# A change to a kernel

A Trainium2 kernel in raw Bass. Each change is traced through the code before it is run; then its result is given, and at the end why.

## The inputs

The reference program's inputs, by name, type and shape:

~~~text
x: float32 [4096, 128]
adj: float32 [4096, 4096]
L0_gnn_W: float32 [128, 128]
L0_gnn_b: float32 [128]
L1_gnn_gat_W: float32 [3, 128, 128]
L1_gnn_gat_a: float32 [3, 256, 1]
L1_gnn_edge_Wih: float32 [384, 128]
L1_gnn_edge_Whh: float32 [384, 128]
L1_gnn_edge_bih: float32 [384]
L1_gnn_edge_bhh: float32 [384]
L1_gnn_node_Wih: float32 [384, 128]
L1_gnn_node_Whh: float32 [384, 128]
L1_gnn_node_bih: float32 [384]
L1_gnn_node_bhh: float32 [384]
L2_gnn_W: float32 [128, 128]
L2_gnn_bias: float32 [128]
L2_gnn_b: float32 [1]
L3_gnn_evals: float32 [4096]
L3_gnn_t: float32 [1]
~~~

## The kernel

This version passes the check below. Parts that the changes do not touch are left out, as marked.

~~~python
from contextlib import ExitStack, contextmanager
import concourse.bass as bass
from concourse import mybir
ALU = mybir.AluOpType
ACT = mybir.ActivationFunctionType
F32 = mybir.dt.float32
BF16 = mybir.dt.bfloat16
I32 = mybir.dt.int32
AX_X = mybir.AxisListType.X
P = 128
N = 4096
D = 128
NT = N // P
HEADS = 3
RING = 4
LN_EPS = 1e-5
ALPHA = 0.2
BIG = float(2.0**100)
CH = 1024
TPC = CH // P
# ... lines 21 to 29 left out
def wait_from(eng, sem, value):
    if not isinstance(value, int) or value > 0:
        eng.wait_ge(sem, value)
class Chain:
    def __init__(self, eng, sem):
        self.eng, self.sem, self.n = eng, sem, 0
# ... lines 36 to 39 left out
def build(nc, t_in, out, stop=99, force_signed=True):
    with ExitStack() as ctx:
        def sb(name, shape, dt=F32, c=ctx):
            return c.enter_context(nc.sbuf_tensor(name, shape, dt))
        live = []
        def sem(name):
            live.append(nc.alloc_semaphore(name=name))
            return live[-1]
# ... lines 48 to 51 left out
        ps = ctx.enter_context(nc.psum_tensor("banks", [P, 8, 512], F32))
        ident = sb("ident", [P, P])
        identb = sb("identb", [P, P], BF16)
        offdiag = sb("offdiag", [P, P])
        negdiag = sb("negdiag", [P, P])
# ... lines 57 to 113 left out
        with ExitStack() as c01:
# ... lines 115 to 119 left out
            with ExitStack() as c0:
# ... lines 121 to 123 left out
                s_id0, s_id, s_w, s_x = sem("id_memset"), sem("id_ready"), sem("w0_in"), sem("x_in")
# ... lines 125 to 128 left out
                with nc.Block() as block:
                    @block.sync
                    def _(sp):
# ... lines 132 to 137 left out
                        sp.dma_start(x[:, :].rearrange("p (t c) -> p t c", c=P), x_node).then_inc(s_x, 16)
                        def load(t, u, r):
                            wait_from(sp, s_rowused, t - RING + 1)
                            sp.dma_start(ring[u][:, :], adj[bass.ts(t, P), :]).then_inc(s_row[u], 16)
                        tiles(sp, load, RING)
                    @block.gpsimd
                    def _(pool):
                        nc.gpsimd.memset(ident[:, :], 0.0).then_inc(s_id0, 1)
                        nc.gpsimd.memset(identb[:, :], 0.0).then_inc(s_id0, 1)
                        nc.gpsimd.memset(offdiag[:, :], 1.0).then_inc(s_id0, 1)
                        nc.gpsimd.memset(negdiag[:, :], 0.0).then_inc(s_id0, 1)
# ... lines 149 to 153 left out
                    def _(pe):
                        pe.wait_ge(s_id, 4)
                        pe.wait_ge(s_x, 16)
# ... lines 157 to 181 left out
                    def _(dve):
                        dve.wait_ge(s_w, 96)
                        for q in range(NT // 4):
                            dve.wait_ge(s_h, q + 1)
                            nc.vector.tensor_tensor(
# ... lines 187 to 189 left out
                                ALU.add).then_inc(s_hev, 1)
                        def row_sum(t, u, r):
                            dve.wait_ge(s_row[u], r * 16 + 16)
                            nc.vector.tensor_reduce(rowsum[:, bass.ds(t, 1)], ring[u][:, :], AX_X,
                                                    ALU.add).then_inc(s_rowused, 1)
# ... lines 195 to 211 left out
            with nc.Block() as block:
# ... lines 213 to 236 left out
                def _(dve):
                    tmp = col[:, 0:P]
                    def residual(t, u, r):
                        dve.wait_ge(s_agg, t + 1)
                        nc.vector.tensor_tensor(tmp, ps[:, u % 2, 0:D], g[:, bass.ts(t, P)],
                                                ALU.add).then_inc(s_ev, 1)
                        dve.wait_ge(s_ev, t + 1)
                        nc.vector.scalar_tensor_tensor(out=x[:, bass.ts(t, P)], in0=tmp, scalar=rinv[:, bass.ds(t, 1)],
                                                       in1=x[:, bass.ts(t, P)], op0=ALU.mult,
                                                       op1=ALU.add).then_inc(s_c, 1)
                        dve.wait_ge(s_c, t + 1)
                        nc.vector.bn_stats(stats[:, bass.ts(t, 6)], x[:, bass.ts(t, P)]).then_inc(s_c2, 1)
# ... lines 249 to 260 left out
        def gru(src, x, base, dst, wih, whh, bias, scale, own, steps, first_act=None, after_dve=None, sync=None):
# ... lines 262 to 269 left out
            def on_pe(pe):
                def body(q):
# ... lines 272 to 279 left out
                    for k in range(4):
# ... lines 281 to 283 left out
                        nc.tensor.matmul(ps[:, 2 + k, 256:384], srcT[:, c], wih[:, 256:384], start=False, stop=True,
                                         skip_group_check=True)
# ... lines 286 to 290 left out
            def on_act(act):
                def body(q):
# ... lines 293 to 297 left out
                    nc.scalar.activation(rz3, pre3[:, :, 0:256], ACT.Tanh, scale=0.5).then_inc(s_rz, 1)
# ... lines 299 to 305 left out
            def on_dve(dve):
                def body(q):
                    dve.wait_ge(s_gate, q + 1)
                    nc.vector.tensor_tensor(pre3, ps[:, 2:6, :],
                                            bias[:, :].rearrange("p (a c) -> p a c", a=1).broadcast_to([P, 4, 512]),
                                            ALU.add).then_inc(s_pre, 1)
# ... lines 312 to 320 left out
                    nc.vector.tensor_tensor(cand3, cand3, pre3[:, :, 256:384], ALU.add).then_inc(s_nin, 1)
# ... lines 322 to 352 left out
        with ExitStack() as c1:
            hW = sb("hW", [P, NT * HEADS * D], c=c1)
            prow = sb("prow", [P, N], BF16, c=c1)
            esc = sb("esc", [P, 2 * HEADS * NT], c=c1)
            flag = sb("flag", [P, 1], I32, c=c1)
            with ExitStack() as ca:
# ... lines 359 to 421 left out
                with ExitStack() as cl:
                    R1 = 2
                    ring = [sb(f"ring1_{i}", [P, N], c=cl) for i in range(R1)]
                    pos = [sb(f"pos{i}", [P, N], BF16, c=cl) for i in range(2)]
                    neg = [sb(f"neg{i}", [P, N], BF16, c=cl) for i in range(2)]
                    raw = sb("raw", [P, NT * 2 * UC], c=cl)
                    s_blk = [sem(f"blk1_in{i}") for i in range(R1)]
                    s_dz, s_pos, s_neg, s_ns, s_pn, s_rd = [sem(f"sums_{k}") for k in (
                        "diag_cleared", "positive", "negative", "ns_psum", "pn_psum", "read")]
                    with nc.Block() as block:
# ... lines 432 to 439 left out
                        def _(dve):
                            def masks(t, u, r):
                                dve.wait_ge(s_blk[u], r * 16 + 16)
                                d = ring[u][:, bass.ts(t, P)]
                                nc.vector.tensor_tensor(d, d, offdiag[:, :], ALU.mult).then_inc(s_dz, 1)
                                dve.wait_ge(s_dz, t + 1)
# ... lines 446 to 452 left out
                        def _(pe):
                            def sums(t, u, r):
                                pe.wait_ge(s_blk[u], r * 16 + 16)
                                pe.wait_ge(s_dz, t + 1)
# ... lines 457 to 461 left out
                                for m, (mask, ready) in enumerate(((pos[u], s_pos), (neg[u], s_neg))):
                                    pe.wait_ge(ready, t + 1)
                                    for j in range(NT):
                                        last = nc.tensor.matmul(ps[:, 2 + u, m * UC:(m + 1) * UC],
                                                                mask[:, j * P:(j + 1) * P],
# ... lines 467 to 471 left out
                        def _(act):
                            def keep(t, u, r):
                                act.wait_ge(s_ns, t + 1)
                                nc.scalar.copy(ns[:, bass.ts(t, P)], ps[:, u, 0:D])
                                act.wait_ge(s_pn, t + 1)
                                nc.scalar.copy(raw[:, bass.ts(t, 2 * UC)], ps[:, 2 + u, 0:2 * UC]).then_inc(s_rd, 1)
                            tiles(act, keep, R1)
                    s_c, s_any, s_anyc, s_e, s_ec, s_row, s_wr, s_pm, s_pt, s_pe_, s_z = [sem(f"score_{k}") for k in (
                        "chain", "any", "any_sbuf", "e", "e_rows", "rowT", "written", "pcol", "ptr", "prow", "z")]
# ... lines 481 to 484 left out
                    pcol = sb("pcol", [P, N], BF16, c=cl)
                    rem = sb("rem", [P, HEADS * NT], c=cl)
                    with nc.Block() as block:
                        @block.vector
                        def _(dve):
# ... lines 490 to 494 left out
                            for m in range(2):
                                link(nc.vector.tensor_tensor(s4[:, :, m, :], r4[:, :, m, 12:18], r4[:, :, m, 6:12], ALU.add))
                                link(nc.vector.tensor_tensor(s4[:, :, m, :], s4[:, :, m, :], r4[:, :, m, 0:6], ALU.add))
                            e4 = esc[:, :].rearrange("p (s h t) -> p s h t", s=2, h=HEADS)
                            for h in range(HEADS):
                                for s in range(2):
                                    link(nc.vector.tensor_tensor(e4[:, s, h, :], s4[:, :, s, 2 * h],
                                                                 s4[:, :, 1 - s, 2 * h + 1], ALU.add))
                            link(nc.vector.tensor_scalar(sm[:, 0:192], esc[:, :], ALPHA, None, ALU.mult))
# ... lines 504 to 519 left out
                        def _(pe):
# ... lines 521 to 527 left out
                            for q in range(NT // 4):
                                if q >= 2:
                                    pe.wait_ge(s_pe_, q - 1)
                                for k in range(4):
                                    t = 4 * q + k
                                    last = nc.tensor.transpose(
                                        ps[:, q % 2, :].bitcast(BF16)[:, k * P:(k + 1) * P], pcol[:, t * P:(t + 1) * P],
                                        identb[:, :])
                                last.then_inc(s_pt, 1)
                        @block.scalar
                        def _(act):
# ... lines 539 to 545 left out
                            for q in range(NT // 4):
                                act.wait_ge(s_pt, q + 1)
                                nc.scalar.copy(prow[:, q * 512:(q + 1) * 512],
                                               ps[:, q % 2, :].bitcast(BF16)[:, 0:512]).then_inc(s_pe_, 1)
                            act.wait_ge(s_wr, 32)
                with ExitStack() as cg:
                    own = gru_buffers(cg, "edge")
                    wih, whh = sb("edge_wih", [P, 384], c=cg), sb("edge_whh", [P, 384], c=cg)
                    braw, bias = sb("edge_braw", [P, 768], c=cg), sb("edge_bias", [P, 512], c=cg)
                    s_in, s_b, s_fin, s_dn = sem("edge_in"), sem("edge_bias_ready"), sem("edge_done"), sem("edge_out")
                    pe_f, act_f, dve_f = gru(ns, x, x, ns, wih, whh, bias, diag, own, "edge")
                    with nc.Block() as block:
# ... lines 558 to 573 left out
                        def _(dve):
                            dve.wait_ge(s_in, 48)
                            gru_bias(dve, Chain(dve, s_b), braw, bias)
                            dve_f(dve)
                            nc.vector.tensor_copy(col[:, 0:1], diag[:, 0:1]).then_inc(s_fin, 1)
            if stop == 2:
                with ExitStack() as cd:
                    x = sb("dbg", [P, N], c=cd)
# ... lines 582 to 592 left out
                eng.load(found, flag[0:1, 0:1])
                with eng.If_eq(found, int(signed)):
                    yield
            SLOTS, EXPD, WGT = 6, 3, 2
            with ExitStack() as cl:
                ebc = sb("ebc", [P, HEADS * N], c=cl)
                blk = [sb(f"at{i}", [P, N], c=cl) for i in range(2)]
                row = sb("row", [P, N], c=cl)
                score = sb("score", [P, SLOTS * CH], c=cl)
# ... lines 602 to 605 stand in the diff
                mrow = [sb(f"mrow{i}", [P, HEADS * P], BF16, c=cl) for i in range(2)]
                nmax = [sb(f"nmax{i}", [P, HEADS], c=cl) for i in range(2)]
                nrem = sb("nrem", [P, HEADS], c=cl)
                mx = sb("mx", [P, HEADS * NCH], c=cl)
                den = sb("den", [P, HEADS * NT * NCH], c=cl)
                iden = sb("iden", [P, HEADS], c=cl)
                es = [sb(f"es{i}", [P, D], c=cl) for i in range(2)]
                s_ebc, s_row, s_mask, s_top, s_top1, s_nm, s_den = [sem(f"gat_{k}") for k in (
                    "ebc_in", "row_in", "mask_steps", "max", "head_max", "negmax", "den")]
                s_blk = [sem(f"gat_blk_in{i}") for i in range(2)]
                s_part, s_mcol, s_mtr, s_mrow, s_lt, s_x, s_r, s_b, s_num = [sem(f"gat_{k}") for k in (
                    "part_steps", "mcol", "mcol_T", "mrow", "maskT", "exponent", "expd", "weighted", "summed")]
                s_e, s_es = sem("gat_es_steps"), sem("gat_es")
                s_eout = [sem(f"gat_es_out{i}") for i in range(2)]
                s_id2, s_init = sem("gat_init"), sem("gat_mcol_init")
                Q = HEADS * NCH
                def blocks(eng, body, start=0):
                    for t in range(start, 2):
                        body(t, t, 2)
                    with eng.Fori(1, NT // 2 - 1) as r:
                        body(r * 2, 0, 2)
                        body(r * 2 + 1, 1, 2)
                    body(NT - 2, 0, 1)
                    body(NT - 1, 1, 0)
                with nc.Block() as block:
                    @block.sync
                    def _(sp):
                        with only_if_signed(sp, False):
                            for h in range(HEADS):
                                sp.dma_start(ebc[:, h * N:(h + 1) * N],
                                             e_dram[h:h + 1, :].broadcast_to([P, N])).then_inc(s_ebc, 16)
                            def rows(t):
                                for c in range(NCH):
                                    wait_from(sp, s_top, t * Q - NCH + c + 1)
                                    sp.dma_start(row[:, c * CH:(c + 1) * CH],
                                                 adj[bass.ts(t, P), c * CH:(c + 1) * CH]).then_inc(s_row, 16)
                            def store(t, u):
                                sp.wait_ge(s_es, t + 1)
                                sp.dma_start(sup_dram[:, bass.ts(t, P)], es[u][:, :]).then_inc(s_eout[u], 16)
                            rows(0)
                            for u in range(2):
                                sp.dma_start(blk[u][:, :], adjT[u]).then_inc(s_blk[u], 16)
                            rows(1)
                            rows(2)
                            def load(t, u, left):
                                if left:
                                    rows(t + 1)
                                sp.wait_ge(s_b, (t - 1) * Q)
                                sp.dma_start(blk[u][:, :], adjT[t]).then_inc(s_blk[u], 16)
# ... lines 655 to 661 left out
                    def _(dve):
                        with only_if_signed(dve, False):
                            def row_mask(t):
                                dve.wait_ge(s_row, (t + 1) * 16 * NCH)
                                nc.vector.tensor_scalar(row[:, :], row[:, :], 0.0, -BIG, ALU.is_equal,
                                                        ALU.mult).then_inc(s_mask, 1)
                                dve.wait_ge(s_mask, t * 2 + 1)
                                d = row[:, bass.ts(t, P)]
                                nc.vector.tensor_tensor(d, d, negdiag[:, :], ALU.add).then_inc(s_mask, 1)
                            def row_piece(t, u, k):
                                h, c = k // NCH, k % NCH
                                slot = k % SLOTS
                                nc.vector.tensor_tensor_reduce(score[:, slot * CH:(slot + 1) * CH],
                                                               row[:, c * CH:(c + 1) * CH],
                                                               ebc[:, h * N + c * CH:h * N + (c + 1) * CH], 1.0, -3.0e38,
                                                               ALU.add, ALU.max, mx[:, k:k + 1]).then_inc(s_top, 1)
# ... lines 678 to 683 left out
                                nc.vector.tensor_scalar(nmax[u][:, h:h + 1], nrem[:, h:h + 1], -BIG / 2, -1.0, ALU.max,
                                                        ALU.mult).then_inc(s_nm, 1)
                            def slot_free(t, k):
                                wait_from(dve, s_den, t * Q + k + 1 - SLOTS)
                            def max_parts(t, u):
# ... lines 689 to 692 left out
                                for k in range(PARTS):
                                    s0 = PARTS + k
                                    part = mcol[:, s0:s0 + 2 * (P + KROWS) + 1:P + KROWS]
# ... lines 696 to 698 left out
                                        break
                                    n += 1
                                    ins.then_inc(s_part, 1)
                                    dve.wait_ge(s_part, t * 4 + n)
                                    n += 1
# ... lines 704 to 719 stand in the diff
                                                        ALU.mult).then_inc(s_b, 1)
                            def combine(t, u):
                                dve.wait_ge(s_den, (t + 1) * Q)
                                wait_from(dve, s_es, t)
                                nc.vector.tensor_reduce(iden[:, :], den[:, bass.ds(t * Q, Q)]
                                                        .rearrange("p (h c) -> p h c", c=NCH), AX_X,
                                                        ALU.add).then_inc(s_e, 1)
                                dve.wait_ge(s_e, t * 5 + 1)
                                nc.vector.tensor_scalar(iden[:, :], iden[:, :], 1e-30, float(HEADS),
                                                        ALU.max, ALU.mult).then_inc(s_e, 1)
# ... lines 730 to 735 left out
                                for h in range(HEADS):
                                    a = ps[:, 4 + u, h * D:(h + 1) * D]
                                    if h == 0:
                                        ins = nc.vector.tensor_scalar(es[u][:, :], a, iden[:, 0:1], None, ALU.mult)
                                    else:
                                        ins = nc.vector.scalar_tensor_tensor(out=es[u][:, :], in0=a,
                                                                             scalar=iden[:, h:h + 1], in1=es[u][:, :],
                                                                             op0=ALU.mult, op1=ALU.add)
                                    if h < HEADS - 1:
                                        ins.then_inc(s_e, 1)
                                        dve.wait_ge(s_e, t * 5 + 4 + h)
                                    else:
                                        ins.then_inc(s_es, 1)
                            nc.vector.memset(mcol[:, :], 0.0).then_inc(s_id2, 1)
                            dve.wait_ge(s_id2, 1)
                            for h in range(HEADS):
                                for k in range(PARTS):
                                    at = h * P + h * KROWS + k
                                    last = nc.vector.memset(mcol[:, at:at + 1], 1.0)
                            last.then_inc(s_init, 1)
                            dve.wait_ge(s_init, 1)
                            dve.wait_ge(s_ebc, 16 * HEADS)
                            for t in range(2):
                                row_mask(t)
                                dve.wait_ge(s_mask, t * 2 + 2)
                                for k in range(Q):
# ... lines 762 to 768 stand in the diff
                                    for k in pieces:
                                        slot_free(t + 2, k)
                                    if q == 1 and left == 2:
                                        dve.wait_ge(s_mask, (t + 2) * 2 + 2)
                                    weigh(t, u, q)
                                    if q == 0 and not (isinstance(t, int) and t == 0):
                                        combine(t - 1, 1 - u)
                                    if q == 0 and left == 2:
                                        row_mask(t + 2)
# ... lines 778 to 784 stand in the diff
                                    combine(t, u)
                            blocks(dve, body)
                    @block.tensor
                    def _(pe):
                        with only_if_signed(pe, False):
                            def exponents(t, u, q):
# ... lines 791 to 801 stand in the diff
                                        j = c * TPC + b * 4 + k
                                        last = nc.tensor.matmul(ps[:, bank, k * P:(k + 1) * P], prow[:, j * P:(j + 1) * P],
                                                                mrow[u][:, h * P:(h + 1) * P], start=False, stop=True,
                                                                skip_group_check=True)
                                last.then_inc(s_x, 1)
                            def weighted_sum(t, u, q):
                                h, c = q // NCH, q % NCH
                                pe.wait_ge(s_b, t * Q + q + 1)
                                if q == 0:
                                    wait_from(pe, s_es, t - 1)
                                for k in range(TPC):
                                    j = c * TPC + k
                                    last = nc.tensor.matmul(ps[:, 4 + u, h * D:(h + 1) * D],
                                                            wgt[q % WGT][:, k * P:(k + 1) * P],
# ... lines 816 to 818 left out
                            def turn_max(t):
                                pe.wait_ge(s_mcol, t + 1)
                                wait_from(pe, s_mrow, t)
                                for h in range(HEADS):
                                    last = nc.tensor.transpose(ps[:, 6, :].bitcast(BF16)[:, h * P:(h + 1) * P],
                                                               mcol[:, h * P:(h + 1) * P], identb[:, :])
# ... lines 825 to 829 left out
                            def body(t, u, left):
                                for q in range(Q):
                                    if q + 2 < Q:
                                        exponents(t, u, q + 2)
                                    elif left:
                                        exponents(t + 1, 1 - u, q + 2 - Q)
                                    weighted_sum(t, u, q)
                                    if q == 3 and left:
                                        turn_max(t + 1)
                            blocks(pe, body)
                    @block.scalar
                    def _(act):
                        with only_if_signed(act, False):
                            def row_sum(t, u, k):
                                slot = k % SLOTS
                                act.wait_ge(s_nm, t * HEADS + k // NCH + 1)
                                piece = score[:, slot * CH:(slot + 1) * CH]
                                nc.scalar.activation(piece, piece, ACT.Exp, bias=nmax[u][:, k // NCH:k // NCH + 1],
                                                     accum_out=den[:, bass.ds(t * Q + k, 1)]).then_inc(s_den, 1)
                            def max_row(t, u):
                                act.wait_ge(s_mtr, t + 1)
                                nc.scalar.copy(mrow[u][:, :], ps[:, 6, :].bitcast(BF16)[:, 0:HEADS * P]).then_inc(s_mrow, 1)
                            def body(t, u, left):
                                for q in range(Q):
                                    act.wait_ge(s_x, t * Q + q + 1)
                                    wait_from(act, s_b, t * Q + q + 1 - EXPD)
                                    nc.scalar.activation(expd[q % EXPD][:, :], ps[:, 2 * (q % 2):2 * (q % 2) + 2, :]
                                                         .rearrange("p a c -> p (a c)"), ACT.Exp).then_inc(s_r, 1)
                                    if q < NCH:
                                        if left and not (isinstance(t, int) and t == 0):
                                            row_sum(t + 1, 1 - u, q + Q - NCH)
                                    elif left == 2:
                                        row_sum(t + 2, u, q - NCH)
                                    if q == 4 and left:
                                        max_row(t + 1, 1 - u)
                            for t in range(2):
                                for k in range(Q):
                                    row_sum(t, t, k)
                                if t == 0:
                                    max_row(0, 0)
                            blocks(act, body)
            with ExitStack() as cl:
                blk, row, pb, qb, score, wgt = [sb(f"signed_{k}", [P, N], c=cl) for k in (
                    "blk", "row", "p_row", "q_row", "score", "wgt")]
                dcol = sb("signed_dcol", [P, HEADS * NT], c=cl)
                ones = sb("signed_ones", [P, P], c=cl)
                mdiag = sb("signed_mdiag", [P, P], c=cl)
                nmax, den, iden = [sb(f"signed_{k}", [P, 1], c=cl) for k in ("nmax", "den", "iden")]
                es = sb("signed_es", [P, D], c=cl)
                s_adj, s_sc, s_v0, s_v, s_nm, s_dg, s_mb, s_den, s_w, s_ex, s_wt, s_num, s_es, s_out = [
                    sem(f"signed_{k}") for k in (
                        "adj_in", "scores_in", "constants", "steps", "negmax", "max_diag", "max_row",
                        "den", "exponent", "expd", "weighted", "summed", "es", "es_out")]
# ... lines 883 to 890 left out
                with nc.Block() as block:
                    @block.sync
                    def _(sp):
                        def load(t):
                            wait_from(sp, s_wt, t * HEADS)
                            sp.dma_start(row[:, :], adj[bass.ts(t, P), :]).then_inc(s_adj, 16)
                            sp.dma_start(blk[:, :], adjT[t]).then_inc(s_adj, 16)
                            for h in range(HEADS):
                                wait_from(sp, s_w, t * HEADS + h)
                                sp.dma_start(pb[:, :], e_dram[h:h + 1, :].broadcast_to([P, N])).then_inc(s_sc, 16)
                                sp.dma_start(qb[:, :], e_dram[HEADS + h:HEADS + h + 1, :]
                                             .broadcast_to([P, N])).then_inc(s_sc, 16)
                        each_tile(sp, load)
                    @block.tensor
                    def _(pe):
                        def body(t):
                            for h in range(HEADS):
# ... lines 908 to 911 left out
                                for j in range(NT):
                                    last = nc.tensor.matmul(ps[:, 1, 0:D], wgt[:, j * P:(j + 1) * P],
# ... lines 914 to 918 left out
                    def _(act):
                        def body(t):
                            for h in range(HEADS):
                                act.wait_ge(s_nm, t * HEADS + h + 1)
                                nc.scalar.activation(wgt[:, :], score[:, :], ACT.Exp, bias=nmax[:, 0:1],
# ... lines 924 to 927 left out
                            act.dma_start(sup_dram[:, bass.ts(t, P)], es[:, :]).then_inc(s_out, 16)
                        each_tile(act, body, lambda: act.wait_ge(s_out, NT * 16))
                    @block.vector
                    def _(dve):
                        def body(t):
# ... lines 933 to 938 left out
                            for m in (row, blk):
                                d = m[:, bass.ts(t, P)]
                                link(nc.vector.tensor_tensor(d, d, offdiag[:, :], ALU.mult))
                            s3, b3 = [m[:, :].rearrange("p (j i) -> p j i", i=P) for m in (score, blk)]
                            for h in range(HEADS):
                                dve.wait_ge(s_sc, (t * HEADS + h) * 32 + 32)
                                link(nc.vector.tensor_tensor(pb[:, :], pb[:, :], qb[:, :], ALU.subtract))
                                link(nc.vector.scalar_tensor_tensor(out=score[:, :], in0=row[:, :], scalar=0.0,
                                                                    in1=pb[:, :], op0=ALU.is_gt, op1=ALU.mult))
                                link(nc.vector.tensor_tensor(score[:, :], score[:, :], qb[:, :], ALU.add))
                                link(nc.vector.tensor_scalar(qb[:, :], row[:, :], 0.0, -BIG, ALU.is_equal, ALU.mult))
                                link(nc.vector.tensor_tensor(score[:, :], score[:, :], qb[:, :], ALU.add))
                                link(nc.vector.tensor_reduce(nmax[:, :], score[:, :], AX_X, ALU.max))
                                nc.vector.tensor_scalar(nmax[:, :], nmax[:, :], -BIG / 2, -1.0, ALU.max,
                                                        ALU.mult).then_inc(s_nm, 1)
                                dve.wait_ge(s_nm, t * HEADS + h + 1)
                                nc.vector.tensor_scalar(mdiag[:, :], ident[:, :], nmax[:, 0:1], None,
                                                        ALU.mult).then_inc(s_dg, 1)
# ... lines 957 to 959 left out
                                link(nc.vector.scalar_tensor_tensor(out=s3, in0=b3, scalar=0.0,
                                                                    in1=dj.broadcast_to([P, NT, P]), op0=ALU.is_gt,
                                                                    op1=ALU.mult))
                                link(nc.vector.tensor_tensor(s3, s3, qj.broadcast_to([P, NT, P]), ALU.add))
                                dve.wait_ge(s_mb, t * HEADS + h + 1)
                                link(nc.vector.tensor_tensor(s3, s3, ps[:, 0, 0:P].rearrange("p (a i) -> p a i", a=1)
                                                             .broadcast_to([P, NT, P]), ALU.add))
                                link(nc.vector.tensor_scalar(qb[:, :], blk[:, :], 0.0, -BIG, ALU.is_equal, ALU.mult))
                                nc.vector.tensor_tensor(score[:, :], score[:, :], qb[:, :], ALU.add).then_inc(s_w, 1)
                                dve.wait_ge(s_ex, t * HEADS + h + 1)
                                nc.vector.tensor_tensor(wgt[:, :], score[:, :], blk[:, :], ALU.mult).then_inc(s_wt, 1)
                                link(nc.vector.tensor_scalar(iden[:, :], den[:, :], 1e-30, float(HEADS), ALU.max,
                                                             ALU.mult))
                                link(nc.vector.reciprocal(iden[:, :], iden[:, :]))
                                dve.wait_ge(s_num, t * HEADS + h + 1)
                                if h == 0:
                                    wait_from(dve, s_out, t * 16)
                                    link(nc.vector.tensor_scalar(es[:, :], ps[:, 1, 0:D], iden[:, 0:1], None, ALU.mult))
                                    continue
                                ins = nc.vector.scalar_tensor_tensor(out=es[:, :], in0=ps[:, 1, 0:D],
                                                                     scalar=iden[:, 0:1], in1=es[:, :],
                                                                     op0=ALU.mult, op1=ALU.add)
# ... lines 982 to 991 left out
        with ExitStack() as c2:
            x = sb("x2", [P, N], c=c2)
            with ExitStack() as cg:
                x1, es, edge = [sb(f"node_{k}", [P, N], c=cg) for k in ("x1", "support", "edge")]
                own = gru_buffers(cg, "node")
                wih, whh = sb("node_wih", [P, 384], c=cg), sb("node_whh", [P, 384], c=cg)
                braw, bias = sb("node_braw", [P, 768], c=cg), sb("node_bias", [P, 512], c=cg)
                s_in, s_b, s_n, s_ta, s_fa = [sem(f"node_{k}") for k in ("in", "bias_ready", "norm", "root_in", "root_out")]
                pe_f, act_f, dve_f = gru(es, x1, edge, x, wih, whh, bias, diag, own, "node",
                                         after_dve=lambda dve: norm_dve(dve, Chain(dve, s_n), x, s_ta, s_fa))
                with nc.Block() as block:
# ... lines 1003 to 1019 left out
                    def _(dve):
                        dve.wait_ge(s_in, 96)
                        gru_bias(dve, Chain(dve, s_b), braw, bias)
# ... lines 1023 to 1030 left out
            with ExitStack() as cl:
                xhT = sb("xhT", [P, N], c=cl)
                XW = D + 1
                x1s = sb("x_ones", [P, NT * XW], c=cl)
                agg = sb("agg2", [P, N], c=cl)
                bs = sb("bscale", [P, 1], c=cl)
                w2, b2b = sb("w2", [P, D], c=cl), sb("bias2", [P, D], c=cl)
                blk = [sb(f"blk2_{i}", [P, N], c=cl) for i in range(RING)]
                tnh = [sb(f"tnh{i}", [P, CH], c=cl) for i in range(2)]
                expd = [sb(f"expd2_{i}", [P, CH], c=cl) for i in range(2)]
                wgt = [sb(f"wgt2_{i}", [P, CH], c=cl) for i in range(2)]
# ... lines 1042 to 1076 left out
                s_x, s_t, s_r, s_b, s_num, s_d, s_ag = [sem(f"cos_{k}") for k in (
# ... lines 1078 to 1087 left out
                with nc.Block() as block:
                    @block.sync
                    def _(sp):
                        def load(t, u, last):
                            wait_from(sp, s_b, (t - RING + 1) * Q)
                            sp.dma_start(blk[u][:, :], adjT[t]).then_inc(s_blk[u], 16)
                        cos_tiles(sp, load)
                    @block.tensor
                    def _(pe):
                        def cosines(t, u, q):
# ... lines 1098 to 1103 left out
                            last.then_inc(s_x, 1)
                        def weighted_sum(t, u, q):
                            pe.wait_ge(s_b, t * Q + q + 1)
# ... lines 1107 to 1124 left out
                    def _(act):
                        def tanh(t, q):
                            act.wait_ge(s_x, t * Q + q + 1)
                            wait_from(act, s_r, t * Q + q - 1)
                            nc.scalar.activation(tnh[q % 2][:, :], ps[:, 2 * (q % 2):2 * (q % 2) + 2, :]
                                                 .rearrange("p a c -> p (a c)"), ACT.Tanh,
                                                 scale=bs[:, 0:1]).then_inc(s_t, 1)
                        tanh(0, 0)
                        def body(t, u, last):
                            for q in range(Q):
# ... lines 1135 to 1139 left out
                                wait_from(act, s_b, t * Q + q - 1)
                                nc.scalar.activation(expd[q % 2][:, :], tnh[q % 2][:, :], ACT.Exp,
                                                     scale=8.0).then_inc(s_r, 1)
                        cos_tiles(act, body)
                    @block.vector
                    def _(dve):
                        def finish(t, u):
# ... lines 1147 to 1149 left out
                            nc.vector.tensor_scalar(agg[:, bass.ts(t, P)], ps[:, 4 + u % 2, 0:D], rec[:, 0:1], None,
                                                    ALU.mult).then_inc(s_ag, 1)
                        def body(t, u, last):
                            for q in range(Q):
# ... lines 1154 to 1157 left out
                                nc.vector.tensor_tensor(wgt[q % 2][:, :], expd[q % 2][:, :],
                                                        blk[u][:, q * CH:(q + 1) * CH], ALU.mult).then_inc(s_b, 1)
# ... lines 1160 to 1166 left out
                with nc.Block() as block:
# ... lines 1168 to 1184 left out
                    def _(dve):
                        for q in range(NT // 4):
                            dve.wait_ge(s_l, q + 1)
                            y4 = x[:, q * 512:(q + 1) * 512]
                            nc.vector.tensor_tensor(y4, y4, ps[:, 2 + q % 2, :], ALU.add).then_inc(s_y, 1)
                            dve.wait_ge(s_y, 2 * q + 1)
                            nc.vector.tensor_tensor(y4.rearrange("p (k c) -> p k c", c=D),
                                                    y4.rearrange("p (k c) -> p k c", c=D),
                                                    b2b[:, :].rearrange("p (a c) -> p a c", a=1).broadcast_to([P, 4, D]),
                                                    ALU.add).then_inc(s_y, 1)
# ... lines 1195 to 1208 left out
            with ExitStack() as cl:
# ... lines 1210 to 1214 left out
                for half in range(2):
                    src, operand = (adjC, x) if half == 0 else (adjT, spec)
                    s_blk = [sem(f"heat{half}_blk_in{i}") for i in range(RING)]
                    s_sum, s_ev, s_st = [sem(f"heat{half}_{k}") for k in ("summed", "read", "stats")]
                    s_n, s_ta, s_fa, s_done = [sem(f"heat{half}_{k}") for k in ("norm", "root_in", "root_out", "done")]
                    with nc.Block() as block:
# ... lines 1221 to 1241 left out
                        def _(act):
                            if half == 0:
                                act.wait_ge(s_co, 1)
                                nc.scalar.activation(coef[:, :], coef[:, :], ACT.Exp, scale=-1.0).then_inc(s_coef, 1)
# ... lines 1246 to 1248 left out
                        def _(dve):
                            if half == 0:
                                link = Chain(dve, s_c)
                                link(nc.vector.tensor_scalar(teff[:, :], tval[:, :], 1e-8, None, ALU.max))
                                nc.vector.tensor_scalar(coef[:, :], evals[:, :], teff[:, 0:1], None,
                                                        ALU.mult).then_inc(s_co, 1)
                                dve.wait_ge(s_coef, 1)
                                def scale(t, u, r):
                                    dve.wait_ge(s_sum, t + 1)
                                    nc.vector.tensor_scalar(spec[:, bass.ts(t, P)], ps[:, u % 2, 0:D],
                                                            coef[:, bass.ds(t, 1)], None, ALU.mult).then_inc(s_ev, 1)
                                tiles(dve, scale, RING)
                            else:
                                def residual(t, u, r):
                                    dve.wait_ge(s_sum, t + 1)
                                    xt = x[:, bass.ts(t, P)]
                                    nc.vector.tensor_tensor(xt, xt, ps[:, u % 2, 0:D], ALU.add).then_inc(s_ev, 1)
                                    dve.wait_ge(s_ev, t + 1)
                                    nc.vector.bn_stats(stats[:, bass.ts(t, 6)], xt).then_inc(s_st, 1)
# ... lines 1268 to 1271 left out
def layouts(inp):
    import numpy as np
    adj = np.ascontiguousarray(inp["adj"])
    blk = adj.reshape(NT, P, NT, P)
# ... lines 1276 to 1315 left out
~~~

## The check

Each version is built for the chip and then run in the instruction-level simulator with its race detector on. The run must end, and the outputs must be finite and agree with the reference within bounds. A version can fail by a data race, a semaphore race, a deadlock, NaN or inf, wrong values, a read of memory that it has not written, or a refusal by the build. The simulator fills memory that was never written with NaN and refuses most reads of bytes that still belong to an earlier tile.

## Change 1, to the kernel above

~~~diff
--- before.py
+++ after.py
@@ -599,7 +599,6 @@
                 blk = [sb(f"at{i}", [P, N], c=cl) for i in range(2)]
                 row = sb("row", [P, N], c=cl)
                 score = sb("score", [P, SLOTS * CH], c=cl)
-                maskT = [sb(f"maskT{i}", [P, N], BF16, c=cl) for i in range(2)]
                 expd = [sb(f"expd{i}", [P, CH], c=cl) for i in range(EXPD)]
                 wgt = [sb(f"wgt{i}", [P, CH], c=cl) for i in range(WGT)]
                 mcol = sb("mcol", [P, HEADS * P], BF16, c=cl)
@@ -704,20 +703,19 @@
                                     nc.vector.tensor_tensor(nrem[:, :], src[:, :], part, ALU.subtract).then_inc(s_part, 1)
                                     dve.wait_ge(s_part, t * 4 + n)
                                     src = nrem
-                            def block_mask(t, u, r16):
+                            def clear_diagonal(t, u, r16):
                                 dve.wait_ge(s_blk[u], r16)
-                                wait_from(dve, s_x, (t - 1) * Q)
-                                nc.vector.tensor_scalar(maskT[u][:, :], blk[u][:, :], 0.0, -BIG, ALU.is_equal,
-                                                        ALU.mult).then_inc(s_lt, 1)
-                                dve.wait_ge(s_lt, t * 2 + 1)
-                                d = maskT[u][:, bass.ts(t, P)]
-                                nc.vector.tensor_tensor(d, d, negdiag[:, :], ALU.add).then_inc(s_lt, 1)
+                                d = blk[u][:, bass.ts(t, P)]
+                                nc.vector.tensor_tensor(d, d, offdiag[:, :], ALU.mult).then_inc(s_lt, 1)
                             def weigh(t, u, q):
                                 c = q % NCH
                                 dve.wait_ge(s_r, t * Q + q + 1)
                                 wait_from(dve, s_num, t * Q + q + 1 - WGT)
-                                nc.vector.tensor_tensor(wgt[q % WGT][:, :], expd[q % EXPD][:, :], blk[u][:, c * CH:(c + 1) * CH],
-                                                        ALU.mult).then_inc(s_b, 1)
+                                if q == 0:
+                                    dve.wait_ge(s_lt, t + 1)
+                                nc.vector.scalar_tensor_tensor(out=wgt[q % WGT][:, :], in0=expd[q % EXPD][:, :], scalar=1.0,
+                                                               in1=blk[u][:, c * CH:(c + 1) * CH], op0=ALU.min,
+                                                               op1=ALU.mult).then_inc(s_b, 1)
                             def combine(t, u):
                                 dve.wait_ge(s_den, (t + 1) * Q)
                                 wait_from(dve, s_es, t)
@@ -762,7 +760,7 @@
                                     slot_free(t, k)
                                     row_piece(t, t, k)
                                 max_parts(t, t)
-                            block_mask(0, 0, 16)
+                            clear_diagonal(0, 0, 16)
                             def body(t, u, left):
                                 for q in range(Q):
                                     pieces = {0: [], 1: [0], 2: [1, 2]}.get(q, [q]) if left == 2 else []
@@ -778,7 +776,7 @@
                                     for k in pieces:
                                         row_piece(t + 2, u, k)
                                     if q == 6 and left:
-                                        block_mask(t + 1, 1 - u, (t + 1 - (1 - u)) * 8 + 16)
+                                        clear_diagonal(t + 1, 1 - u, (t + 1 - (1 - u)) * 8 + 16)
                                     if q == Q - 1 and left == 2:
                                         max_parts(t + 2, u)
                                 if not left:
@@ -791,18 +789,12 @@
                                 h, c = q // NCH, q % NCH
                                 wait_from(pe, s_r, t * Q + q - 1)
                                 if q == 0:
-                                    pe.wait_ge(s_lt, (t + 1) * 2)
                                     pe.wait_ge(s_mrow, t + 1)
-                                for b in range(CH // 512):
-                                    bank = 2 * (q % 2) + b
-                                    nc.tensor.matmul(ps[:, bank, :], identb[:, :],
-                                                     maskT[u][:, c * CH + b * 512:c * CH + (b + 1) * 512],
-                                                     start=True, stop=False, skip_group_check=True)
-                                    for k in range(4):
-                                        j = c * TPC + b * 4 + k
-                                        last = nc.tensor.matmul(ps[:, bank, k * P:(k + 1) * P], prow[:, j * P:(j + 1) * P],
-                                                                mrow[u][:, h * P:(h + 1) * P], start=False, stop=True,
-                                                                skip_group_check=True)
+                                for k in range(TPC):
+                                    j = c * TPC + k
+                                    last = nc.tensor.matmul(ps[:, 2 * (q % 2) + k // 4, (k % 4) * P:(k % 4 + 1) * P],
+                                                            prow[:, j * P:(j + 1) * P], mrow[u][:, h * P:(h + 1) * P],
+                                                            start=True, stop=True)
                                 last.then_inc(s_x, 1)
                             def weighted_sum(t, u, q):
                                 h, c = q // NCH, q % NCH
~~~

### Trace

1. The hunks, in order.
- Hunk 1 drops the two `maskT` tiles from SBUF.
- Hunk 2 replaces `block_mask` by `clear_diagonal`, an in-place multiply of `blk[u][:, bass.ts(t, P)]` by `offdiag`, with one increment of `s_lt` per tile instead of two. `weigh` gains `dve.wait_ge(s_lt, t + 1)` at `q == 0` and now writes `min(expd, 1.0) * blk` into `wgt`.
- Hunks 3 and 4 rename the two calls and keep the `s_blk` values.
- Hunk 5 removes `pe.wait_ge(s_lt, (t + 1) * 2)` and the identity matmul that seeded banks 0 to 3 with the mask. The eight `prow` x `mrow` matmuls now carry `start=True, stop=True`.

2. Constants. `TPC` = 1024/128 = 8. The line defining `NCH` is not printed; N/CH = 4 fits `c * CH` covering `row`, which gives `Q` = 12.

3. PSUM addressing. For q = 0, k = 0..3 write bank 0 at columns 0, 128, 256, 384, and k = 4..7 write bank 1 at the same columns. For q = 11, banks 2 and 3 are written, with c = 3 and j = 24..31. The old index `c * TPC + b * 4 + k` gave the same j at the same bank and column. ACT reads `ps[:, 2 * (q % 2):2 * (q % 2) + 2, :]`, and all 1024 columns are written on each trip.

4. Does `start=True` on each matmul damage a neighbour in the bank? The Trainium skill, "PSUM — Partial Sum Buffer", states that such a matmul clears the written-bits of the whole bank but not the data, then overwrites its own columns. It warns about a second group clearing the bits of an open one. Each group here is one matmul with `start=True, stop=True`, so none stays open and nothing accumulates later. The operands are the same bf16 slices as before, and each output is 128 fp32 columns inside one bank.

5. Waits lost on PE. The `s_lt` wait guarded only `maskT`, which PE no longer reads. Bank reuse stays under `wait_from(pe, s_r, t * Q + q - 1)`: piece g = t·12 + q waits for the Exp of piece g − 2, the last reader of the same banks. For g = 2 it waits for `s_r` ≥ 1; for g = 383, for 382. `mrow[u]` stays under `pe.wait_ge(s_mrow, t + 1)`.

6. Waits lost on DVE. `wait_from(dve, s_x, (t - 1) * Q)` protected `maskT[u]` from being overwritten while PE read it; the tile is gone. `dve.wait_ge(s_lt, t * 2 + 1)` ordered the two mask steps; one step remains.

7. `s_lt` counts. `clear_diagonal(0, 0, 16)` raises it to 1, and `weigh(0, 0, 0)` waits for 1. At t = 0, q = 6, `clear_diagonal(1, 1, 16)` raises it to 2, and `weigh(1, 1, 0)` waits for 2. At t = 30 (`left` = 1) the call for tile 31 raises it to 32 with r16 = (31 − 1)·8 + 16 = 256, the sixteenth load of `blk[1]`. `weigh(31, 1, 0)` waits for 32. The increment for tile t + 1 is issued after the wait for t + 1 in DVE's own stream, so only one increment can meet each wait.

8. The new write into `blk[u]`. Is it ordered against the DMA that fills the tile? `dve.wait_ge(s_blk[u], r16)` stands in front of it. Is it ordered against the next load? The load of tile t + 2 waits on `sp.wait_ge(s_b, (t - 1) * Q)`, which for that tile is (t + 1)·12, the last `weigh` of tile t. That `weigh` follows the `s_lt` wait at q = 0, so the chain runs write, `s_lt`, `weigh`, `s_b`, DMA. The reads of the diagonal come at c = t // 8, that is q = 0, 4, 8 for tile 0 and q = 3, 7, 11 for tile 31, all behind that wait. While the write runs, the neighbouring `weigh` calls read the other tile of `blk`, and `row_piece` touches `row`, `score` and `mx`.

9. `offdiag` is an outer fp32 tile, set by `nc.gpsimd.memset(offdiag[:, :], 1.0)` in the first block and already read by `masks` in an earlier block. All operands are fp32 in SBUF from partition 0. `scalar_tensor_tensor` has two SBUF tensor inputs and an immediate, within the two streams of VectorE. SBUF use shrinks by 2 × 8 KiB per partition.

10. Can the waits form a cycle? PE lost a wait. DVE gained one on an increment that sits earlier in its own stream and depends only on `s_blk`. `clear_diagonal(t + 1)` at q = 6 needs the load that waited for `s_b` ≥ t·12, reached when tile t − 1 ended. No new cycle arises.

11. Values on edges. The exponent is built from `prow` and `mrow`, where `max_parts` places the row maximum taken over `row + ebc` in `row_piece`. On an edge the exponent is a score less the maximum over the same edges, so at most about 0, and `min(·, 1.0)` trims only rounding above 1. The diagonal had `negdiag` added, which gave a zero weight; now `offdiag` zeroes the factor from `blk`. Off the edges `blk` is 0, so the product is 0 once the minimum is finite.

12. Can Exp overflow now that the mask is gone? Before, `-BIG` was added wherever `blk` was 0, so `expd` was 0 there. Now ACT evaluates Exp of a non-neighbour's score less the row maximum. For a row with neighbours this must exceed about 88 to overflow fp32; the score scale comes from `esc`, whose inputs are left out. For a row with no off-diagonal edge every masked score is near `-BIG`, the clamp `-BIG / 2, -1.0, ALU.max, ALU.mult` gives `nmax` near 2^99, and a maximum of that size in `mrow` would send the exponent to about 2^99 and `expd` to inf. The lines of `max_parts` that choose the source are left out, as is the input data. `min(inf, 1.0)` = 1 and 1 × 0 = 0, so `wgt` would stay finite; only `expd` would hold inf on the way.

13. Weighing. Steps 3 to 10 found no unordered access, no ambiguous wait, no cycle and no illegal operand. The riskiest new access is the in-place write to `blk[u]`, closed by `dve.wait_ge(s_lt, t + 1)` toward `weigh` and by `sp.wait_ge(s_b, (t - 1) * Q)` toward the next load. The one open risk is an inf in `expd` from step 12, which depends on the data: it needs an isolated node or a score spread above 88, and no printed line shows either. It ranks as possible, not certain. The forecast is that the version passes, with inf on the way as the next most likely outcome.

Verdict before the run: it passes the check (chance of passing: 77 in 100).

### Result

The version produced NaN or inf.

~~~text
NonfiniteError: dt.float32@banks_set:[[4096, 128], [1, 1024]]_acted has 325 nonfinite elements, 0.247955322265625%
~~~

## Trying a fix

Step 12 found this fault. The message names `banks`, pitch 4096 and 1024 columns, the PSUM input of ACT's Exp into `expd`; its 325 nonfinite elements are not whole 128-partition columns, so a score spread is likely. The exponent must be capped before Exp.

~~~diff
--- before.py
+++ after.py
@@ -617,5 +617,5 @@
                 s_e, s_es = sem("gat_es_steps"), sem("gat_es")
                 s_eout = [sem(f"gat_es_out{i}") for i in range(2)]
-                s_id2, s_init = sem("gat_init"), sem("gat_mcol_init")
+                s_id2, s_init, s_flip = sem("gat_init"), sem("gat_mcol_init"), sem("gat_capped")
                 Q = HEADS * NCH
                 def blocks(eng, body, start=0):
@@ -847,5 +847,9 @@
                                     wait_from(act, s_b, t * Q + q + 1 - EXPD)
                                     nc.scalar.activation(expd[q % EXPD][:, :], ps[:, 2 * (q % 2):2 * (q % 2) + 2, :]
-                                                         .rearrange("p a c -> p (a c)"), ACT.Exp).then_inc(s_r, 1)
+                                                         .rearrange("p a c -> p (a c)"), ACT.Relu,
+                                                         scale=-1.0).then_inc(s_flip, 1)
+                                    act.wait_ge(s_flip, t * Q + q + 1)
+                                    nc.scalar.activation(expd[q % EXPD][:, :], expd[q % EXPD][:, :], ACT.Exp,
+                                                         scale=-1.0).then_inc(s_r, 1)
                                     if q < NCH:
                                         if left and not (isinstance(t, int) and t == 0):
~~~

Relu of the negated exponent, then Exp of its negative, gives exp(min(x, 0)), which is min(exp(x), 1): finite everywhere and unchanged for the weights. `s_flip` orders the two passes, and `s_r` still follows the bank read. New risks are one more semaphore, Relu in the build, and a value fault so far hidden, such as lost precision in rows without edges. None looks likely, so a pass is expected. Chance of passing: 88 in 100.

The patched version passed the check.

The run confirms that capping the exponent before Exp ends the nonfinite result. It was not run on a chip. The patch cures the fault that the message reports, since `expd` no longer becomes nonfinite. By the code's arithmetic `wgt` should hold the same values with or without it. It gives up a single ACT pass per piece, taking a second pass and the semaphore `s_flip`, and leaves `op0=ALU.min` in `weigh` redundant. Score spread as the source stays likely, not shown. A DVE minimum on the banks between `s_x` and Exp would be another place.

## Why change 1 failed

The deciding rule comes from the message: the activation's own result must be finite, and the clamp acts one instruction later. Before the change the `identb` × `maskT` matmul put `-BIG` on non-edges and the diagonal, so Exp gave 0 there. By the code's arithmetic min(inf, 1) × 0 = 0, so likely only the checker objects. This is not run on a chip.

The trace in hindsight. Step 12 reached the mechanism, but steps 11 and 13 discounted it. Step 11 said "`min(·, 1.0)` trims only rounding above 1", which is true on edges but does not ask what the clamp does elsewhere. Off the edges `blk` is 0, and any finite `expd` times 0 is already 0. There the clamp matters only when `expd` is not finite, which is a printed hint that overflow was possible.

Step 12 ended with "only `expd` would hold inf on the way". The run shows that the simulator stops at an inf on the way, so the sentence describes a failure.

Step 13 said "no printed line shows either" and took the absence of a printed score scale as support for a pass. The new clamp, and a mask that the kernel above applied before Exp although `weigh` already multiplied by `blk`, both pointed the other way. The patched version passed with the exponent capped at 0 before Exp and with the waits of steps 5, 7 and 8 kept; those steps hold.

To carry over. When a change moves a softmax mask from before Exp to after it, check whether the subtracted maximum bounds the masked-out entries too. A clamp added after Exp can signal an expected inf, and the simulator rejects that inf at the activation itself.
